# A change to a kernel

A Trainium2 kernel in raw Bass. Each change is traced through the code before it is run; then its result is given, and at the end why.

## The inputs

From the reference program:

~~~python
kernel_name = 'mk_conv_attn_hybrid_d4_conv_nhwc768_r4_341aa6'
~~~

The reference program's inputs, by name, type and shape:

~~~text
x: float32 [8, 16, 16, 192]
L0_conv_norm1_w: float32 [192]
L0_conv_norm1_b: float32 [192]
L0_conv_qkv_w: float32 [192, 576]
L0_conv_qkv_b: float32 [576]
L0_conv_proj_w: float32 [192, 192]
L0_conv_proj_b: float32 [192]
L0_conv_rel_pos_h: float32 [27, 16]
L0_conv_rel_pos_w: float32 [27, 16]
L0_conv_norm2_w: float32 [192]
L0_conv_norm2_b: float32 [192]
L0_conv_fc1_w: float32 [192, 768]
L0_conv_fc1_b: float32 [768]
L0_conv_fc2_w: float32 [768, 192]
L0_conv_fc2_b: float32 [192]
L1_conv_w1: float32 [2, 8, 24, 24]
L1_conv_w2: float32 [2, 8, 24, 24]
L1_conv_b1: float32 [2, 8, 24]
L1_conv_b2: float32 [2, 8, 24]
L2_attn_Wqkv: float32 [192, 576]
L2_attn_bqkv: float32 [576]
L2_attn_Wo: float32 [192, 192]
L2_attn_bo: float32 [192]
L2_attn_Wconv: float32 [12, 1, 33, 1]
L2_ffn_router_w: float32 [8, 192]
L2_ffn_w1: float32 [8, 512, 192]
L2_ffn_w2: float32 [8, 192, 512]
L3_attn_w_qkv: float32 [192, 576]
L3_attn_w_proj: float32 [192, 192]
L3_ffn_router_w: float32 [192, 8]
L3_ffn_w1: float32 [8, 192, 768]
L3_ffn_b1: float32 [8, 768]
L3_ffn_w2: float32 [8, 768, 192]
L3_ffn_b2: float32 [8, 192]
~~~

## The kernel

This version passes the check below. Parts that the changes do not touch are left out, as marked.

~~~python
import math
from contextlib import ExitStack, contextmanager
import concourse.bass as bass
from concourse import mybir
F32 = mybir.dt.float32
BF16 = mybir.dt.bfloat16
F16 = mybir.dt.float16
I32 = mybir.dt.int32
U32 = mybir.dt.uint32
ALU = mybir.AluOpType
ACT = mybir.ActivationFunctionType
AX = mybir.AxisListType
B, HH, WW, C = 8, 16, 16, 192
T = HH * WW
P = 128
NT = B * T // P
TI = T // P
NH, HD = 12, 16
# ... lines 19 to 22 left out
WQ = W0 // 2
EXT = T - W0
PADS = W0 - 4
# ... lines 26 to 33 left out
def free(ap, *dims):
    return bass.AP(tensor=ap.tensor, offset=ap.offset, ap=[list(ap.ap[0])] + [list(d) for d in dims])
def rows(ap, offset, *dims):
    return bass.AP(tensor=ap.tensor, offset=offset, ap=[list(d) for d in dims])
# ... lines 38 to 41 left out
    for (sem, _), value in zip(waits, values):
# ... lines 43 to 45 left out
class Stage:
    def __init__(self, nc, name):
        self.nc, self.name, self.ctx, self.used = nc, name, ExitStack(), []
    def __enter__(self):
        self.ctx.__enter__()
        return self
    def __exit__(self, *e):
        left = self.ctx.__exit__(*e)
        numbers = sorted(self.used)
        first = 0
        for k in range(1, len(numbers) + 1):
            if k == len(numbers) or numbers[k] != numbers[k - 1] + 1:
                self.nc.gpsimd.sem_clear(range(numbers[first], numbers[k - 1] + 1))
                first = k
        return left
    def sb(self, name, shape, dt=F32):
        return self.ctx.enter_context(self.nc.sbuf_tensor(f"{self.name}_{name}", shape, dt))
    def ps(self, name, shape=(P, 512), dt=F32):
        return self.ctx.enter_context(self.nc.psum_tensor(f"{self.name}_{name}", list(shape), dt))
    def sem(self, name):
        sem = self.ctx.enter_context(self.nc.semaphore(f"{self.name}_{name}"))
        self.used.append(sem.num)
        return sem
    def sems(self, names):
        return [self.sem(n) for n in names.split()]
    def block(self, drained=True):
        return self.ctx.enter_context(self.nc.Block(no_gpsimd_drain=not drained))
def carve(buf, **shapes):
    tiles, at = {}, 0
# ... lines 75 to 85 left out
        for dst, src in self.transfers:
# ... lines 87 to 91 left out
        self.nc, self.G, self.eps = st.nc, G, eps
# ... lines 93 to 95 left out
        self.parts_done, self.mv_done, self.pow_done, self.kept = st.sems("stat_parts stat_mv stat_pow stat_kept")
# ... lines 97 to 100 left out
        for sem, value in ready:
# ... lines 102 to 114 left out
    def __init__(self, st, G, weights=None, tiles=None):
        self.st, self.G, self.weights = st, G, weights
        self.xn, self.both = tiles or (st.sb("xn", [P, 2, TI, C]), st.sb("xT", [CH, 2, 2 * T]))
        self.xT = [self.both[:, :, u * T:(u + 1) * T] for u in range(2)]
        self.psT = [st.ps(f"psT{u}") for u in range(2)]
# ... lines 120 to 124 left out
            nc.vector.tensor_scalar(self.xn[:, u, t, :], self.G["X"][:, bass.ds(k, 1), :].rearrange("p a c -> p (a c)"),
                                    self.G["MEAN"][:, bass.ds(k, 1)], self.G["RSTD"][:, bass.ds(k, 1)],
                                    ALU.subtract, ALU.mult).then_inc(self.normed, 1)
# ... lines 128 to 133 left out
                mm = nc.tensor.transpose(ps[:, k, t * P:(t + 1) * P], self.xn[:, u, t, k * CH:(k + 1) * CH], self.G["ident"][:, :])
# ... lines 135 to 164 left out
    def __init__(self, st, G, name, prt, dims, n=2, dmas=1, rests=(), lasting=None):
        self.G, self.n, self.unit = G, n, 16 * dmas
# ... lines 167 to 204 left out
    return bass.AP(tensor=base.tensor, offset=base.offset, ap=[list(d) for d in dims])
# ... lines 206 to 210 left out
def opening(nc, G, x, w, w_conv, consts, lasting):
    with Stage(nc, "l0q") as st:
        ROWS = HB * WS
        late = carve(G["early1"], W=(CH, 2, 3 * C), KF0=(CH, 2, T), KF1=(CH, 2, T))
        W, KF = late["W"], (late["KF0"], late["KF1"])
# ... lines 216 to 230 left out
        ident_in, w_in, b_in, vb_in, tables_in, taps_in, first_in, kb_in, kb_out = st.sems("ident_in w_in b_in vb_in tables_in taps_in first_in kb_in kb_out")
# ... lines 232 to 236 left out
        block = st.block()
# ... lines 238 to 372 left out
                nc.tensor.matmul(psE[:, 0:P], G["ident"][:, :], G["ident"][:, :], start=True, stop=True)
# ... lines 374 to 389 left out
                nc.tensor.matmul(psR[:, :], G["ident"][0:CH, :], QF[:, 0, c % 4 * 2 * T:(c % 4 + 1) * 2 * T], start=True, stop=True)
# ... lines 391 to 504 left out
GQ = 4
HG = NH // GQ
MROW = 3
# ... lines 508 to 513 left out
        self.G, self.out = G, out
        self.XN = st.sb("XN", [P, NT, C])
        self.xT = [st.sb(f"xT{u}", [CH, 2, T]) for u in range(2)]
        self.psL = st.ps("psL")
        self.normed, self.turned, self.xT_done, self.l_mm = st.sems("normed turned xT_done l_mm")
        self.x_kept, self.x_out, self.xn_kept = st.sems("x_kept x_out xn_kept")
    def normalise(self, nc, i):
        G = self.G
        for k in range(TI * i, TI * (i + 1)):
            nc.vector.tensor_scalar(self.XN[:, k, :], G["X"][:, k, :], G["MEAN"][:, k:k + 1], G["RSTD"][:, k:k + 1], ALU.subtract, ALU.mult).then_inc(self.normed, 1)
# ... lines 524 to 528 left out
                mm = nc.tensor.transpose(ps[:, k, t * P:(t + 1) * P], self.XN[:, TI * i + t, k * CH:(k + 1) * CH], self.G["ident"][:, :])
# ... lines 530 to 545 left out
        X, xn = self.G["X"][:, tiles, :], self.G["xn3"]
# ... lines 547 to 561 left out
        M = [st.sb(f"M{k}", [MROW * GQ, W2], BF16) for k in range(2)]
# ... lines 563 to 568 left out
        V = G["VA"]
# ... lines 570 to 572 left out
        stack_in, rows_in = [st.sem(f"stack_in{k}") for k in range(ring)], [st.sem(f"rows_in{k}") for k in range(ring)]
        s_full, max_done, split, split_done, m_turned, m_copied = st.sems("s_full max_done split split_done m_turned m_copied")
        t_full, exp_done, av_done, o_copied, grouped, inverted, norm_done = st.sems("t_full exp_done av_done o_copied grouped inverted norm_done")
        o_turned, ot_done, y_full, x_added, ident_done, ones_done = st.sems("o_turned ot_done y_full x_added ident_done ones_done")
        block = st.block()
# ... lines 578 to 685 left out
                    mm = nc.tensor.transpose(psO[k % 2][:, c * P:(c + 1) * P], sums[k % 2][:, c * P:(c + 1) * P], G["ident"][:, :])
# ... lines 687 to 694 left out
                        mm = nc.tensor.transpose(ps[0:CH, c * P:(c + 1) * P], O[p % 2][:, c, a * CH:(a + 1) * CH], G["ident"][:, :])
# ... lines 696 to 713 left out
                nc.tensor.matmul(psS[0][:, 0:NH * 32], G["ident"][:, :], V[:, c, :, :].rearrange("p h d -> p (h d)"), start=True, stop=True)
# ... lines 715 to 826 left out
PKP = EXT * 2
# ... lines 828 to 845 left out
def window_attention(nc, G, w_out, transfers, lasting, mf):
    with Stage(nc, "l0a") as st:
# ... lines 848 to 857 left out
        M = [st.sb(f"M{k}", [MROW * GQ, W2], BF16) for k in range(2)]
# ... lines 859 to 864 left out
        VA, VE, VP = G["VA"], G["VE"], G["VP"]
# ... lines 866 to 868 left out
        stack_in, rows_in = [st.sem(f"stack_in{k}") for k in range(ring)], [st.sem(f"rows_in{k}") for k in range(ring)]
        s_full, max_done, split, split_done, m_turned, m_copied = st.sems("s_full max_done split split_done m_turned m_copied")
        t_full, exp_done, av_done, o_copied, grouped, inverted, norm_done = st.sems("t_full exp_done av_done o_copied grouped inverted norm_done")
# ... lines 872 to 874 left out
        block = st.block()
# ... lines 876 to 938 left out
                        nc.gpsimd.tensor_tensor(G["X"][:, :, :], G["X"][:, :, :], free(G["pb"][:, 0:1], [0, NT], [1, C]), ALU.add).then_inc(x_biased, 1)
# ... lines 940 to 943 left out
        def _(pe):
# ... lines 945 to 969 left out
            def turn_max(k):
# ... lines 971 to 977 left out
                for c in range(5):
                    n = PKP if c == 4 else WQ
                    at = W0 if c == 4 else A0[c // 2] + c % 2 * WQ
# ... lines 981 to 1029 left out
                    mm = nc.tensor.transpose(psO[k % 2][:, c * P:(c + 1) * P], sums[k % 2][:, c * P:(c + 1) * P], G["ident"][:, :])
# ... lines 1031 to 1038 left out
                        mm = nc.tensor.transpose(ps[0:CH, c * P:(c + 1) * P], O[p % 2][:, c, a * CH:(a + 1) * CH], G["ident"][:, :])
# ... lines 1040 to 1054 left out
                        nc.tensor.matmul(psB[:, 0:P], G["ident"][0:CH, :], G["QF"][:, 0, 0:P], start=True, stop=True)
# ... lines 1056 to 1122 left out
        def _(dve):
            dve.wait_ge(zeroed, 2)
            def maxima(n, s):
# ... lines 1126 to 1129 left out
                if j < 2:
                    mx = nc.vector.tensor_reduce(nmax[k % 2][0:WQ, 2 * j:2 * (j + 1), s], psS[item % 2][0:WQ, 0:2 * W0].rearrange("p (t k) -> p t k", t=2),
                                                 AX.X, ALU.max, negate=True)
                else:
                    mx = nc.vector.tensor_reduce(nmax[k % 2][0:PKP, 4:5, s], psS[item % 2][0:PKP, 0:PKP + PADS].rearrange("p (t k) -> p t k", t=1),
# ... lines 1135 to 1169 left out
        self.nc, self.G, self.st = st.nc, G, st
# ... lines 1171 to 1199 left out
        for W in (self.W1, self.W2):
            self.nc.gpsimd.tensor_scalar(W[:, :, 0, :], W[:, :, 2, :], -1.0, None, ALU.mult).then_inc(self.negated, 1)
    def constant_rows(self):
        R, V = CH + 1, self.nc.vector
# ... lines 1204 to 1226 left out
        for sem, value in ready:
# ... lines 1228 to 1252 left out
        V, std, var, rstd = self.nc.vector, self.std, self.var, self.rstd
# ... lines 1254 to 1276 left out
        self.nc, self.G = st.nc, G
        self.xn = G["spare_xn"].rearrange("p (t c) -> p t c", t=4)
        self.xT = G["spare_xT"].rearrange("p (k n) -> p k n", k=2)
# ... lines 1280 to 1297 left out
def l0_mlp(nc, G, w, gn, w_next, mf):
    with Stage(nc, "l0m") as st:
        NP, W2 = B // 2, 2 * T
        W1, b1, Wd, b2 = (G["mlp"][n] for n in ("W1", "b1", "W2", "b2"))
        xn, xT = [mf.xn, st.sb("xn1", [P, 4, 2 * P])], [mf.xT, st.sb("xT1", [P, 2, W2])]
        normed, turned, xT_done = mf.normed, mf.turned, mf.xT_done
        hT = [st.sb(f"hT{b}", [P, MF, W2]) for b in range(2)]
        psT = [st.ps(f"psT{k}") for k in range(2)]
        psH = [st.ps(f"psH{k}") for k in range(4)]
        psY = [st.ps(f"psY{k}") for k in range(2)]
        h_mm, h_done, y_full, x_added, x_biased = st.sems("h_mm h_done y_full x_added x_biased")
        xw_out, permuted, x_in = st.sems("xw_out permuted x_in")
# ... lines 1310 to 1376 left out
        def _(act):
# ... lines 1378 to 1381 left out
            def hidden(p):
                if p >= 2:
                    act.wait_ge(y_full, 2 * (p - 1))
                for m in range(MF):
                    act.wait_ge(h_mm, MF * p + m // 2 * 2 + 2)
                    nc.scalar.activation(hT[p % 2][:, m, :], psH[(MF * p + m) % 4][:, :], ACT.Gelu, bias=b1[:, m:m + 1]).then_inc(h_done, 1)
# ... lines 1388 to 1434 left out
def l1_afno(nc, G, w, consts, transfers, gn, lf):
    with Stage(nc, "l1") as st:
# ... lines 1437 to 1446 left out
        psY = [st.ps(f"psY{u}") for u in range(2)]
        psM, psV = st.ps("psM"), st.ps("psV")
        xs_done, = st.sems("xs_done")
        f_mm, f_done, z1_mm, r_done, c1_done, z2_mm, zb_mm, low_done, c2_done, lowb_done, cb_done, y_mm, x_done = st.sems(
            "f_mm f_done z1_mm r_done c1_done z2_mm zb_mm low_done c2_done lowb_done cb_done y_mm x_done")
        early = Early(st, transfers)
        xw_out, permuted, x_in = st.sems("xw_out permuted x_in")
# ... lines 1454 to 1598 left out
        def _(dve):
# ... lines 1600 to 1602 left out
            def hidden(i, a):
                u = i % 2
                dve.wait_ge(r_done, 2 * i + a + 1)
                if i >= 2:
                    dve.wait_ge(z2_mm, i - 1)
                    dve.wait_ge(zb_mm, i // 2)
                V.tensor_tensor(C1[0:CH, a, :, u * NF:(u + 1) * NF], by_part(UP[u][:, a, :]), by_part(DN[u][:, a, :]), ALU.subtract).then_inc(c1_done, 1)
# ... lines 1610 to 1662 left out
LM = 16
SEG = T // LM
NG = 2 * B
def landmark_tiles(G, buf, w, consts):
    t = G["marks"] = carve(buf, W=(CH, 2, 3 * C), Wo=(CH + 1, 2, C), bones=(CH, CH), vb=(P, C), qkb=(CH, 4), hm=(CH, HB),
                           RW=(CH, 2, E), ones=(P, P), desc=(P, E), tiles_at=(P, SLOT_TILES), before=(P, E, E), steps=(P, NT))
# ... lines 1669 to 1671 left out
class LandmarkFront:
# ... lines 1673 to 1711 left out
    def project(self, bank, i, m0, done):
        W, xT = self.G["marks"]["W"], self.xT[i % 2]
# ... lines 1714 to 1721 left out
    def project_values(self, bank, i):
        W, xT = self.G["marks"]["W"], self.xT[i % 2]
# ... lines 1724 to 1747 left out
def l2_features(nc, G, w, consts, transfers, lf):
    with Stage(nc, "l2p") as st:
# ... lines 1750 to 1756 left out
        psT = [st.ps(f"psT{u}") for u in range(2)]
# ... lines 1758 to 1766 left out
        ident = G["ident"]
# ... lines 1768 to 1898 left out
        def _(dve):
# ... lines 1900 to 1930 left out
            def kept(i):
# ... lines 1932 to 1957 left out
def l2_inverse(nc, G, consts, spare):
    with Stage(nc, "l2i") as st:
        hm, bones = (G["marks"][n] for n in ("hm", "bones"))
        K2L, K3, MB = G["K2L"], G["K3"], G["MB"]
        mx, den, inv, K3C = st.sb("mx", [CH, NG]), st.sb("den", [CH, NG]), st.sb("inv", [CH, NG]), st.sb("K3C", [CH, NG, LM])
        K2, K2T, V0 = (st.sb(n, [CH, NG, CH]) for n in ("K2", "K2T", "V0"))
        WIDE = CH + LM
        U, U2, D = *(st.sb(n, [CH, NG, WIDE]) for n in ("U", "U2")), spare
# ... lines 1966 to 2028 left out
        def _(dve):
# ... lines 2030 to 2073 left out
            for b in range(NBK):
                dve.wait_ge(mb_mm, b + 1)
                nc.vector.tensor_tensor(of_heads(MB[:, gs(b), :]), free(ps[b][0:CH, 0:1], [LM, GB], [0, HB], [1, LM]), masks(GB), ALU.mult).then_inc(mb_done, 1)
# ... lines 2077 to 2079 left out
SLOT_TILES = -(-(2 * B * T + E * (P - 1)) // (2 * P)) * 2
CAP = B * T // E
def route_transfers(G, w_router, transposed, constants_too):
    t, consts = G["marks"], G["consts"]
    out = [(t["RW"][:, k, :], rows(w_router, k * CH, [1, CH], [C, E]) if transposed else w_router[k * CH:(k + 1) * CH, :]) for k in range(2)]
    if constants_too:
# ... lines 2086 to 2092 stand in the diff
        D = 2
        if top == 2:
            XN = st.sb("XN", [P, NT, C])
            xT = [st.sb(f"xT{u}", [CH, 2, T]) for u in range(2)]
# ... lines 2097 to 2100 left out
        RW, ones, desc, tiles_at, before, steps_of = (G["marks"][n] for n in ("RW", "ones", "desc", "tiles_at", "before", "steps"))
        tri, onesb, earlier, count, token = (G[n] for n in ("tri", "onesb", "earlier", "count", "token"))
        grid = lambda name, dt=F32: st.sb(name, [P, NT, E], dt)
        Z, W, EQ, RK = grid("Z"), grid("W"), grid("EQ"), grid("RK")
# ... lines 2105 to 2107 left out
        m, mx, best, den, top_p, drop = (small(n) for n in ("m", "mx", "best", "den", "top_p", "drop"))
# ... lines 2109 to 2116 left out
        psI, psU, psP, psTab = (st.ps(n) for n in ("psI", "psU", "psP", "psTab"))
        if top == 2:
            psT, psL = [st.ps(f"psT{u}") for u in range(2)], st.ps("psL")
            psO, psY = [psU, psP], [psTab, st.ps("psY1")]
        else:
            psL = front.psL
        normed, turned, xT_done, l_mm, kept = st.sems("normed turned xT_done l_mm kept")
# ... lines 2124 to 2131 stand in the diff
        def _(sp):
            extra.sync(sp)
            if top == 2:
                sp.wait_ge(kept, 16 * B)
        @block.tensor
        def _(pe):
            def turn(i):
# ... lines 2139 to 2142 left out
                for t in range(TI):
                    for k in range(2):
                        mm = nc.tensor.transpose(ps[:, k, t * P:(t + 1) * P], XN[:, TI * i + t, k * CH:(k + 1) * CH], G["ident"][:, :])
                mm.then_inc(turned, 1)
            def logits(i):
                pe.wait_ge(xT_done, i + 1)
                for t in range(TI):
                    at = (TI * i + t) * E
                    for k in range(2):
                        mm = nc.tensor.matmul(psL[:, at:at + E], xT[i % 2][:, k, t * P:(t + 1) * P], RW[:, k, :], start=(k == 0), stop=(k == 1))
                mm.then_inc(l_mm, 1)
            def heads_out(i):
                if i >= D:
                    pe.wait_ge(o_done, i - D + 1)
                for a in range(2):
                    mm = nc.tensor.matmul(psO[i % D][0:CH, a * T:(a + 1) * T], G["MB"][:, 2 * i + a, :], G["K1T"][:, a, i * T:(i + 1) * T], start=True, stop=True)
                mm.then_inc(o_mm, 1)
            def project(i):
                pe.wait_ge(o_done, i + 1)
                if i >= D:
                    pe.wait_ge(x_done, i - D + 1)
                else:
                    pe.wait_ge(o_ones, D)
# ... lines 2166 to 2170 left out
            for i in range(B + lag + 1 if top == 2 else 0):
# ... lines 2172 to 2174 left out
                    project(i - 1)
                if lag <= i < B + lag:
# ... lines 2177 to 2182 stand in the diff
            pe.wait_ge(tot_done, 1)
            nc.tensor.matmul(psP[:, 0:NT * E], TT[:, :], earlier[:, 0:NT * E], start=False, stop=True)
            nc.tensor.matmul(psP[:, NT * E:NT * E + E], TT[:, :], earlier[:, NT * E:], start=True, stop=True).then_inc(pre_mm, 1)
# ... lines 2186 to 2203 stand in the diff
                    step[0] += 1
                    ins.then_inc(pool_chain, 1)
# ... lines 2206 to 2208 left out
                then(nc.gpsimd.tensor_tensor(te_cmp[:], free(tiles_at[:, 0:1], [1, SLOT_TILES], [0, E]), free(ends[:, 0:1], [0, SLOT_TILES], [1, E]), ALU.subtract))
                then(nc.gpsimd.tensor_scalar(te_cmp[:], te_cmp[:], 0.0, None, ALU.is_ge))
                for n in (E // 2, E // 4, E // 8):
                    then(nc.gpsimd.tensor_tensor(te_cmp[:, :, 0:n], te_cmp[:, :, 0:n], te_cmp[:, :, n:2 * n], ALU.add))
# ... lines 2213 to 2218 stand in the diff
                step = [0]
                def then(ins):
# ... lines 2221 to 2226 left out
                then(nc.gpsimd.tensor_tensor(GR[:, :], top_p[:, :], TG[:, :, 1], ALU.subtract))
                then(nc.gpsimd.tensor_scalar(GR[:, :], GR[:, :], PIECE, None, ALU.mult))
# ... lines 2229 to 2234 stand in the diff
                act.wait_ge(turned, i + 1)
                if i >= 2:
                    act.wait_ge(l_mm, i - 1)
                nc.scalar.activation(xT[i % 2][:, :, :], psT[i % 2][0:CH, :].rearrange("p (k n) -> p k n", k=2), ACT.Copy).then_inc(xT_done, 1)
                act.dma_start(rows(G["xn"], i * T * row, [row, P], [P * row, TI], [1, C]), XN[:, TI * i:TI * (i + 1), :]).then_inc(kept, 16)
            act.wait_ge(shifted, 1)
            nc.scalar.activation(flat(Z), flat(Z), ACT.Exp).then_inc(exp_done, 1)
        @block.vector
        def _(dve):
            def normalise(i):
                dve.wait_ge(stats.kept, i + 3)
                for k in range(TI * i, TI * (i + 1)):
                    nc.vector.tensor_scalar(XN[:, k, :], G["X"][:, k, :], G["MEAN"][:, k:k + 1], G["RSTD"][:, k:k + 1], ALU.subtract, ALU.mult).then_inc(normed, 1)
            def with_conv(i):
                dve.wait_ge(o_mm, i + 1)
                if i >= D:
                    dve.wait_ge(y_mm, i - D + 1)
                nc.vector.tensor_tensor(XO[i % D][0:CH], psO[i % D][0:CH, :].rearrange("p (a n) -> p a n", a=2), G["CV"][:, :, i * T:(i + 1) * T], ALU.add).then_inc(o_done, 1)
            def residual(i):
                X = G["X"][:, TI * i:TI * (i + 1), :]
                dve.wait_ge(y_mm, i + 1)
                nc.vector.tensor_tensor(X, psY[i % D][:, 0:TI * C].rearrange("p (t c) -> p t c", t=TI), X, ALU.add).then_inc(x_done, 1)
                stats.vector(nc, dve, i, i % 2, (x_done, i + 1))
            if top == 2:
                for k in range(D):
                    nc.vector.memset(XO[k][CH:, 0, :], 1.0).then_inc(o_ones, 1)
                for i in range(B + 2):
                    if i < B:
                        with_conv(i)
                    if 1 <= i < B + 1:
# ... lines 2265 to 2291 stand in the diff
                V.tensor_tensor(MT[:], W[:], over_e(m), ALU.is_equal).then_inc(picked, 1)
            V.tensor_tensor(Z[:], logits_of, over_e(mx), ALU.subtract).then_inc(shifted, 1)
            dve.wait_ge(tot_mm, 1)
# ... lines 2295 to 2300 stand in the diff
            ranks = psP[:, 0:NT * E].rearrange("p (t e) -> p t e", t=NT)
            dve.wait_ge(pre_mm, 1)
            if top == 2:
                link(V.tensor_tensor(over[:], free(psP[:, NT * E:NT * E + 1], [1, E], [0, NT]), free(steps_of[:, 0:1], [0, E], [1, NT]), ALU.is_gt))
                link(V.tensor_reduce(tl[:, :], over[:], AX.X, ALU.add))
                link(V.tensor_tensor(chosen[:], free(tl[:, 0:1], [0, E], [1, E]), before[:, :, :], ALU.mult))
                V.tensor_reduce(base[:, :], chosen[:], AX.X, ALU.add).then_inc(base_done, 1)
# ... lines 2308 to 2313 left out
            else:
# ... lines 2315 to 2319 left out
                link(V.tensor_tensor(SI[:, 0, :], best[:, :], drop[:, :], ALU.add))
            link(V.tensor_scalar(HI[:], SI[:], 7, None, ALU.arith_shift_right))
            link(V.tensor_scalar(LO[:], SI[:], P - 1, None, ALU.bitwise_and))
            n = top * NT
            V.tensor_tensor(OH[:], free(count[:, 0:1], [0, n], [1, TILES]), free(HI[:, 0, 0:1], [1, n], [0, TILES]), ALU.is_equal).then_inc(hot_done, 1)
# ... lines 2325 to 2333 stand in the diff
                    else:
                        dve.wait_ge(pieces_done, 1)
                        V.tensor_tensor(OHT[:].rearrange("p t (w n) -> p t w n", w=WAYS), free(OH[:, 0, 0:1], [TILES, NT], [0, WAYS], [1, TILES]), free(TG[:, 0, 0:1], [WAYS, NT], [1, WAYS], [0, TILES]), ALU.mult).then_inc(hot_done, 1)
            if top == 2:
# ... lines 2338 to 2341 left out
            if top == 2:
                V.tensor_copy(G["tab"][:, :], tab).then_inc(slots_done, 1)
                link(V.tensor_scalar(te[:, :], tab, 0.0, -1.0 - B * T, ALU.is_gt, ALU.mult))
                link(V.tensor_tensor(te[:, :], tab, te[:, :], ALU.add))
                V.tensor_scalar(G["token_at"][:, :], te[:, :], float(B * T), float(B * T - 1), ALU.add, ALU.min).then_inc(slots_done, 1)
# ... lines 2347 to 2354 left out
class ExpertWeights:
    def __init__(self, nc, G, w1t, w2t):
        self.nc, self.G, self.w1t, self.w2t = nc, G, w1t, w2t
    def __call__(self, st):
        self.w_in, = st.sems("w_in")
        return self
    def sync(self, sp):
        half = E * FI // 2
        for j in range(2):
            for p0, count, k, c0 in SPLIT:
                sp.dma_start(self.G["W1T"][p0:p0 + count, k, j * half:(j + 1) * half], rows(self.w1t, c0 * E * FI + j * half, [E * FI, count], [1, half])).then_inc(self.w_in, 16)
            m = E * FI // P // 2
            sp.dma_start(self.G["W2T"][:, j * m:(j + 1) * m, :], rows(self.w2t, j * half * C, [C, P], [P * C, m], [1, C])).then_inc(self.w_in, 16)
        sp.wait_ge(self.w_in, 16 * 8)
RING = 4
def slots_of_pairs(eng, slot):
# ... lines 2371 to 2373 left out
    with eng.Fori(0, pairs // RING - 1) as q:
        for s in range(RING):
            slot(q, s, lambda ahead: True)
    for s in range(RING):
        slot(pairs // RING - 1, s, lambda ahead: s + ahead < RING)
# ... lines 2379 to 2385 stand in the diff
        HT = [[st.sb(f"HT{b}{t}", [P, NM, P]) for t in range(2)] for b in range(2)]
        Y = [st.sb(f"Y{r}", [P, 2, C]) for r in range(RING)]
        psX, psY = st.ps("psX"), st.ps("psY")
        psH = [[st.ps(f"psH{b}{t}") for t in range(2)] for b in range(2)]
        psT = [st.ps(f"psT{t}") for t in range(2)]
        x_in, y_out = rows_in, rows_out
# ... lines 2392 to 2394 left out
        W, gk, den = st.sb("W", [P, NT, E]), [st.sb(f"gk{k}", [P, NT]) for k in range(2)], st.sb("den", [P, NT])
        chain, placed = st.sems("chain placed")
        early = Early(st, transfers)
        block = st.block(drained=False)
# ... lines 2399 to 2407 left out
        def _(pool):
            at = lambda table, k: bass.IndirectOffsetOnAxis(ap=table[:, k:k + 1], axis=0)
            def fetch(p):
                pool.wait_ge(xt_mm, p + 1)
                for t in range(2):
                    pool.indirect_dma_start(out=X[p % RING][:, t, :], out_offset=None, in_=G["xn"], in_offset=at(G["token_at"], 2 * p + t)).then_inc(x_in[p % RING], 16)
            def put(p):
                pool.wait_ge(y_done, p + 3)
                for t in range(2):
# ... lines 2417 to 2423 stand in the diff
                if p + RING < PAIRS:
                    fetch(p + RING)
                put(p)
                if 2 <= p < PAIRS - 2:
                    pool.wait_ge(y_out[(p - 2) % RING], 32 * ((p - 2) // RING + 1))
                    pool.sem_inc(y_free, 1)
        @block.tensor
# ... lines 2431 to 2436 stand in the diff
                pe.wait_ge(xt_done, p + 1)
                for t in range(2):
                    nc.tensor.transpose(psX[:, t * P:(t + 1) * P], X[s % RING][:, t, 0:P], G["ident"][:, :])
                nc.tensor.transpose(psX[halves[0], 2 * P:3 * P], X[s % RING][:, 0, P:], G["ident"][:, :])
                mm = nc.tensor.matmul(psX[halves[1], 2 * P:3 * P], X[s % RING][:, 1, P:], G["ident"][:, :], start=True, stop=True)
# ... lines 2442 to 2516 left out
            def link(ins):
                steps[0] += 1
                ins.then_inc(chain, 1)
                dve.wait_ge(chain, steps[0])
# ... lines 2521 to 2543 left out
class AllExperts:
    def __init__(self, nc, ctx, w1, w2):
# ... lines 2546 to 2549 left out
        self.a_in = [self.st.sem(f"a_in{e}") for e in range(E)]
        self.b_in = [self.st.sem(f"b_in{e}") for e in range(E)]
# ... lines 2552 to 2560 left out
            self.load_second(sp, e)
    def load_first(self, sp, e):
# ... lines 2563 to 2579 stand in the diff
        TC = CAP // P
        @block.sync
# ... lines 2582 to 2588 left out
        def _(pool):
            at = lambda table, k: bass.IndirectOffsetOnAxis(ap=table[:, k:k + 1], axis=0)
            def fetch(e):
                if e >= D:
                    pool.wait_ge(r_done, TC * (e - D + 1))
                for t in range(TC):
                    pool.indirect_dma_start(out=X[e % D][:, t, :], out_offset=None, in_=G["xn3"], in_offset=at(G["token_at"], TC * e + t)).then_inc(x_in[e % D], 16)
            def put(e):
                for t in range(TC):
# ... lines 2598 to 2606 stand in the diff
                put(e)
                if e + D < E:
                    fetch(e + D)
            for b in range(2):
                pool.wait_ge(r_out[b], 16 * TC * (E // 2))
        @block.tensor
        def _(pe):
            def turn(e):
                b = e % 2
                pe.wait_ge(x_in[e % D], (e // D + 1) * 16 * TC)
# ... lines 2617 to 2622 left out
            def hidden(e):
                b = e % 2
                pe.wait_ge(xt_done, e + 1)
                pe.wait_ge(weights.a_in[e], 16)
                for k2 in range(H3):
                    at = H3 * e + k2
                    if at >= 2:
                        pe.wait_ge(h_done, at - 1)
                    bank = psH[at % 2]
                    for h in range(2):
                        m = 2 * k2 + h
                        nc.tensor.matmul(bank[h][:, 0:CAP], W1[e][:, 0, m * P:(m + 1) * P], XT[b][:, 0, :], start=True, stop=False)
                    for h, half in ((0, slice(0, HALF)), (1, slice(HALF, P))):
                        m = 2 * k2 + h
                        mm = nc.tensor.matmul(bank[h][:, 0:CAP], W1[e][half, 1, m * P:(m + 1) * P], XT[b][half, 1, :], start=False, stop=True)
                    mm.then_inc(h_mm, 1)
            def result_of(e):
                b = e % 2
                pe.wait_ge(h_done, H3 * (e + 1))
                pe.wait_ge(weights.b_in[e], 16)
                for t in range(TC):
                    if e >= 1:
                        pe.wait_ge(z_done, TC * (e - 1) + t + 1)
# ... lines 2646 to 2654 stand in the diff
                if e + 2 < E:
                    turn(e + 2)
                result_of(e)
        @block.scalar
        def _(act):
            def hidden(e):
                b = e % 2
                act.wait_ge(weights.a_in[e], 16)
                if e >= 2:
                    act.wait_ge(y_mm, TC * (e - 1))
                for k2 in range(H3):
                    at = H3 * e + k2
                    act.wait_ge(h_mm, at + 1)
                    for h in range(2):
                        m = 2 * k2 + h
                        ge = nc.scalar.activation(HT[b][:, m, :], psH[at % 2][h][:, 0:CAP], ACT.Gelu_apprx_tanh, bias=b1[e][:, m:m + 1])
                    ge.then_inc(h_done, 1)
# ... lines 2672 to 2717 left out
def combined_inputs(nc, G, eps, rows_out):
    with Stage(nc, "l3p") as st:
        W, VA = G["full"]["W"], G["VA"]
        Y = [[st.sb(f"Y{i}{k}", [P, TI, C]) for k in range(2)] for i in range(B)]
        KF, QF = ([st.sb(f"{n}{u}", [CH, 2, T]) for u in range(2)] for n in ("KF", "QF"))
# ... lines 2723 to 2882 left out
class Network:
# ... lines 2884 to 2892 left out
    def sb(self, ctx, **shapes):
        for name, shape in shapes.items():
            self.G[name] = ctx.enter_context(self.nc.sbuf_tensor(name, list(shape), F32))
# ... lines 2896 to 2913 left out
        l0_mlp(self.nc, self.G, self.part("L0_conv_"), gn, self.part("L1_conv_"), mf)
    def fourier(self, gn, lf):
# ... lines 2916 to 2928 stand in the diff
        G["tile_expert"] = alloc("tile_expert", SLOT_TILES, I32)
        G["token_at"] = alloc("token_at", SLOT_TILES, U32)
        G["result_of"] = alloc("result_of", SLOT_TILES, U32)
        G["tab"] = self.tail.enter_context(self.nc.sbuf_tensor("tab", [P, SLOT_TILES], F32))
# ... lines 2933 to 2940 left out
    def full_attention(self, rows_out, front):
        with ExitStack() as ctx:
            G = dict(self.G, VA=ctx.enter_context(self.nc.sbuf_tensor("Vall3", [P, NT, NH, 32], F32)))
            combined_inputs(self.nc, G, 1e-5, rows_out)
            full_attention(self.nc, G, 1e-5, front)
    def one_expert(self, out, front):
        nc, G = self.nc, self.G
        with ExitStack() as ctx:
# ... lines 2949 to 2971 stand in the diff
                front = LastRouterFront(across, net.G, flat_out)
                net.full_attention(rows_out, front)
                net.one_expert(flat_out, front)
# ... lines 2975 to 2994 left out
~~~

## The check

Each version is built for the chip and then run in the instruction-level simulator with its race detector on. The run must end, and the outputs must be finite and agree with the reference within bounds. A version can fail by a data race, a semaphore race, a deadlock, NaN or inf, wrong values, a read of memory that it has not written, or a refusal by the build. The simulator fills memory that was never written with NaN and refuses most reads of bytes that still belong to an earlier tile.

## Change 1, to the kernel above

~~~diff
--- before.py
+++ after.py
@@ -2086,7 +2086,14 @@
         out += [(t[name], consts[name]) for name in ("ones", "desc", "tiles_at", "before", "steps")]
         out += [(G[name][:, :], consts[name]) for name in ("tri", "onesb", "earlier", "count", "token")]
     return out
-def route(nc, G, name, top, side, front=None):
+def spare_rows(G, n, width):
+    return [G["spare_xn"][:, u * 2 * width:(u + 1) * 2 * width].rearrange("p (t c) -> p t c", t=2) for u in range(n)]
+def gather_rows(nc, X, src, table, k, row_in):
+    nc.gpsimd.indirect_dma_start(out=X, out_offset=None, in_=src, in_offset=bass.IndirectOffsetOnAxis(ap=table[:, k:k + 1], axis=0)).then_inc(row_in, 16)
+def dense(nc, G, bank, n):
+    for c in range(n):
+        nc.tensor.matmul(bank[:, :], G["ident"][:, :], G["X"][:].rearrange("p t c -> p (t c)")[:, 0:512], start=True, stop=True)
+def route(nc, G, name, top, side, first_in, front=None):
     with Stage(nc, name) as st:
         TILES = SLOT_TILES if top == 2 else B * T // P
         row = C
@@ -2124,8 +2131,9 @@
         exp_done, probs, imp_mm, tot_mm, tot_done, pre_mm, hot_done, low_done, tab_mm, chain, slots_done = st.sems(
             "exp_done probs imp_mm tot_mm tot_done pre_mm hot_done low_done tab_mm chain slots_done")
         picked, shifted, top_done, pool_chain, pieces_done, tiles_done, base_done = st.sems("picked shifted top_done pool_chain pieces_done tiles_done base_done")
+        inverted = st.sem("inverted")
         extra = side(st)
-        block = st.block()
+        block = st.block(drained=False)
         flat = lambda g: g[:].rearrange("p t e -> p (t e)")
         logits_of = psL[:, 0:NT * E].rearrange("p (t e) -> p t e", t=NT)
         @block.sync
@@ -2177,6 +2185,8 @@
                     turn(i - lag)
                 if i >= lag + 1:
                     logits(i - lag - 1)
+            idle = psT[0] if top == 2 else psI
+            dense(nc, G, idle, top)
             pe.wait_ge(picked, 1)
             nc.tensor.matmul(psU[:, 0:P], flat(MT), onesb[:, :], start=True, stop=True).then_inc(tot_mm, 1)
             nc.tensor.matmul(psP[:, 0:NT * E], tri[:, :], flat(MT), start=True, stop=False)
@@ -2186,18 +2196,28 @@
             if top == 2:
                 pe.wait_ge(probs, 1)
                 nc.tensor.matmul(psI[:, 0:NT * E], ones[:, :], flat(Pb), start=True, stop=True).then_inc(imp_mm, 1)
+                dense(nc, G, idle, 8)
+                pe.wait_ge(low_done, 1)
+                dense(nc, G, idle, 3)
+            else:
+                dense(nc, G, idle, 6)
             pe.wait_ge(hot_done, 2)
             for k in range(top):
+                if k:
+                    dense(nc, G, idle, 3)
                 pe.wait_ge(low_done, k + 1)
                 for t in range(NT):
                     mm = nc.tensor.matmul(psTab[:, 0:WAYS * TILES], OL[k][:, t, :], OHT[:, k * NT + t, :], start=(k == 0 and t == 0), stop=(k == top - 1 and t == NT - 1))
             mm.then_inc(tab_mm, 1)
+            dense(nc, G, idle, 5)
         if top == 2:
             @block.gpsimd
             def _(pool):
                 stats.init(pool)
                 for i in range(B):
                     stats.gpsimd(nc, pool, i, i % 2)
+                pool.wait_ge(inverted, 1)
+                nc.gpsimd.tensor_tensor(Pb[:], Z[:], free(den[:, 0:1], [1, NT], [0, E]), ALU.mult).then_inc(probs, 1)
                 pool.wait_ge(base_done, 1)
                 step = [0]
                 def then(ins):
@@ -2213,6 +2233,11 @@
                 then(nc.gpsimd.tensor_scalar(te_cmp[:, :, 0], te_cmp[:, :, 0], float(E - 1), None, ALU.min))
                 nc.gpsimd.tensor_copy(G["tile_expert"][:, :], te_cmp[:, :, 0]).then_inc(tiles_done, 1)
                 pool.wait_ge(tiles_done, 1)
+                pool.wait_ge(probs, 1)
+                pool.wait_ge(kept, 16 * B)
+                pool.wait_ge(slots_done, 2)
+                for t, X in enumerate(spare_rows(G, 1, C)[0][:, t, :] for t in range(2)):
+                    gather_rows(nc, X, G["xn"], G["token_at"], t, first_in)
         else:
             @block.gpsimd
             def _(pool):
@@ -2229,6 +2254,11 @@
                 then(nc.gpsimd.tensor_copy(TG[:, :, 2], GR[:, :]))
                 then(nc.gpsimd.tensor_tensor(GR[:, :], GR[:, :], TG[:, :, 2], ALU.subtract))
                 nc.gpsimd.tensor_scalar(TG[:, :, 3], GR[:, :], PIECE, None, ALU.mult).then_inc(pieces_done, 1)
+                pool.wait_ge(front.x_kept, 16 * (B // 2))
+                pool.wait_ge(front.xn_kept, 16 * (B // 2))
+                pool.wait_ge(slots_done, 1)
+                for t, X in enumerate(spare_rows(G, 1, 2 * C)[0][:, t, :] for t in range(2)):
+                    gather_rows(nc, X, G["xn3"], G["token_at"], t, first_in)
         @block.scalar
         def _(act):
             for i in range(B if top == 2 else 0):
@@ -2265,27 +2295,30 @@
                         residual(i - 1)
                     if i >= 2:
                         normalise(i - 2)
-            dve.wait_ge(*((l_mm, B) if top == 2 else (front.l_mm, B)))
             steps = [0]
             def link(ins):
                 steps[0] += 1
                 ins.then_inc(chain, 1)
                 dve.wait_ge(chain, steps[0])
             V = nc.vector
-            over_e = lambda v: free(v[:, 0:1], [1, NT], [0, E])
-            over_t = lambda v: free(v[:, 0:1], [0, NT], [1, E])
-            link(V.tensor_reduce(mx[:, :], logits_of, AX.X, ALU.max))
-            src, src_max = logits_of, mx
-            for k in range(top):
-                if k:
-                    link(V.scalar_tensor_tensor(RK[:], M[k - 1][:], -3e38, logits_of, ALU.mult, ALU.add))
-                    link(V.tensor_reduce(best[:, :], RK[:], AX.X, ALU.max))
-                    src, src_max = RK[:], best
-                link(V.tensor_tensor(EQ[:], src, over_e(src_max), ALU.is_equal))
-                link(V.tensor_tensor(W[:], EQ[:], over_t(desc), ALU.mult))
-                link(V.tensor_reduce(m[:, :], W[:], AX.X, ALU.max))
-                if top == 2:
-                    link(V.tensor_tensor(M[k][:], W[:], over_e(m), ALU.is_equal))
+            over_e = lambda v, t0=0, n=NT: free(v[:, t0:t0 + 1], [1, n], [0, E])
+            over_t = lambda v, n=NT: free(v[:, 0:1], [0, n], [1, E])
+            for images in ((B - 2, B) if top == 2 else (B,)):
+                dve.wait_ge(l_mm if top == 2 else front.l_mm, images)
+                t0 = 0 if images != B or top == 1 else TI * (B - 2)
+                n, at = TI * images - t0, slice(t0, TI * images)
+                link(V.tensor_reduce(mx[:, at], logits_of[:, at], AX.X, ALU.max))
+                src, src_max = logits_of[:, at], mx
+                for k in range(top):
+                    if k:
+                        link(V.scalar_tensor_tensor(RK[:, at], M[k - 1][:, at], -3e38, logits_of[:, at], ALU.mult, ALU.add))
+                        link(V.tensor_reduce(best[:, at], RK[:, at], AX.X, ALU.max))
+                        src, src_max = RK[:, at], best
+                    link(V.tensor_tensor(EQ[:, at], src, over_e(src_max, t0, n), ALU.is_equal))
+                    link(V.tensor_tensor(W[:, at], EQ[:, at], over_t(desc, n), ALU.mult))
+                    link(V.tensor_reduce(m[:, at], W[:, at], AX.X, ALU.max))
+                    if top == 2:
+                        link(V.tensor_tensor(M[k][:, at], W[:, at], over_e(m, t0, n), ALU.is_equal))
             if top == 2:
                 V.tensor_tensor(MT[:], M[0][:], M[1][:], ALU.add).then_inc(picked, 1)
             else:
@@ -2295,6 +2328,8 @@
             V.tensor_copy(TT[:, :], psU[:, 0:P]).then_inc(tot_done, 1)
             dve.wait_ge(exp_done, 1)
             link(V.tensor_reduce(den[:, :], Z[:], AX.X, ALU.add))
+            if top == 2:
+                V.reciprocal(den[:, :], den[:, :]).then_inc(inverted, 1)
             if top == 1:
                 V.reciprocal(top_p[:, :], den[:, :]).then_inc(top_done, 1)
                 link(V.tensor_scalar(m[:, :], m[:, :], -float(CAP), float(CAP * E - 1), ALU.mult, ALU.add))
@@ -2325,9 +2360,6 @@
             for k in range(top):
                 V.tensor_tensor(OL[k][:], free(count[:, 0:1], [0, NT], [1, P]), free(LO[:, k, 0:1], [1, NT], [0, P]), ALU.is_equal).then_inc(low_done, 1)
                 if k == 0:
-                    if top == 2:
-                        link(V.reciprocal(den[:, :], den[:, :]))
-                        V.tensor_tensor(Pb[:], Z[:], over_e(den), ALU.mult).then_inc(probs, 1)
                     dve.wait_ge(hot_done, 1)
                     if top == 2:
                         V.tensor_tensor(OHT[:].rearrange("p (k t) n -> p k t n", k=top), OH[:].rearrange("p (k t) n -> p k t n", k=top), free(token[:, 0:1], [NT, top], [1, NT], [0, TILES]), ALU.mult).then_inc(hot_done, 1)
@@ -2379,7 +2411,7 @@
 def experts_any(nc, G, transfers, rows_in, rows_out):
     with Stage(nc, "l2e") as st:
         NM, PAIRS = FI // P, SLOT_TILES // 2
-        X = [st.sb(f"X{r}", [P, 2, C]) for r in range(RING)]
+        X = spare_rows(G, 2, C) + [st.sb(f"X{r}", [P, 2, C]) for r in range(2, RING)]
         XT = [st.sb(f"XT{b}", [P, 3, P]) for b in range(2)]
         H = [[st.sb(f"H{b}{t}", [P, FI]) for t in range(2)] for b in range(2)]
         W1R = [st.sb(f"W1R{b}", [P, FI]) for b in range(2)]
@@ -2417,7 +2449,7 @@
                     pool.indirect_dma_start(out=G["ys"], out_offset=at(G["result_of"], 2 * p + t), in_=Y[p % RING][:, t, :], in_offset=None,
                                             bounds_check=2 * B * T - 1, oob_is_err=False).then_inc(y_out[p % RING], 16)
             pool.sem_inc(y_free, RING)
-            for p in range(RING):
+            for p in range(1, RING):
                 fetch(p)
             pool.wait_ge(placed, 1)
             for p in range(PAIRS):
@@ -2431,6 +2463,7 @@
         def _(pe):
             for sem, k in ((xt_mm, RING), (xt_done, 1), (h_mm, 4), (h_done, 4), (ht_mm, 4), (ht_done, 2), (y_mm, 2), (y_done, 2)):
                 pe.sem_inc(sem, k)
+            dense(nc, G, psY, 3)
             def turn_tokens(q, s):
                 p = q * RING + s
                 pe.wait_ge(x_in[s % RING], (q + s // RING) * 32 + 32)
@@ -2563,17 +2596,17 @@
         sp.dma_start(self.A[e][:, :], self.w1[e]).then_inc(self.a_in[e], 16)
     def load_second(self, sp, e):
         sp.dma_start(self.B[e][:, :], self.w2[e]).then_inc(self.b_in[e], 16)
-def experts_each(nc, G, weights, out, front):
+def experts_each(nc, G, weights, out, x_in, front):
     with Stage(nc, "l3e") as st:
         two = lambda name, shape: [st.sb(f"{name}{b}", shape) for b in range(2)]
         D = 4
-        X = [st.sb(f"X{k}", [P, TI, 2 * C]) for k in range(D)]
+        X = spare_rows(G, 1, 2 * C) + [st.sb(f"X{k}", [P, TI, 2 * C]) for k in range(1, D)]
         XT, HT, Z, Y, R = two("XT", [P, 2, CAP]), two("HT", [P, MF, CAP]), two("Z", [P, TI, C]), two("Y", [P, TI, C]), two("R", [P, TI, C])
         gate, table = G["gate_at"], st.sb("table", [P, 1])
         W1, b1, W2, b2 = weights.W1, weights.b1, weights.W2, weights.b2
         psX, psY = [st.ps(f"psX{b}") for b in range(2)], [st.ps(f"psY{t}") for t in range(CAP // P)]
         psH = [[st.ps(f"psH{k}{h}") if (k, h) != (1, 1) else front.psL for h in range(2)] for k in range(2)]
-        x_in, r_out = [st.sem(f"x_in{k}") for k in range(D)], st.sems("r_out0 r_out1")
+        r_out = st.sems("r_out0 r_out1")
         xt_mm, xt_done, h_mm, h_done, y_mm, z_done, y_done, r_done = st.sems("xt_mm xt_done h_mm h_done y_mm z_done y_done r_done")
         H3 = MF // 2
         block = st.block()
@@ -2598,9 +2631,7 @@
                     pool.wait_ge(r_done, TC * e + t + 1)
                     pool.indirect_dma_start(out=out, out_offset=at(G["result_at"], TC * e + t), in_=R[e % 2][:, t, :], in_offset=None,
                                             bounds_check=B * T - 1, oob_is_err=False).then_inc(r_out[e % 2], 16)
-            pool.wait_ge(front.x_kept, 16 * (B // 2))
-            pool.wait_ge(front.xn_kept, 16 * (B // 2))
-            for e in range(D):
+            for e in range(1, D):
                 fetch(e)
             pool.wait_ge(front.x_out, 16 * (B // 2))
             for e in range(E):
@@ -2646,9 +2677,11 @@
                     for m in range(MF):
                         mm = nc.tensor.matmul(psY[t][:, 0:C], HT[b][:, m, t * P:(t + 1) * P], W2[e][:, m, :], start=(m == 0), stop=(m == MF - 1))
                     mm.then_inc(y_mm, 1)
+            dense(nc, G, psY[0], 3)
             turn(0)
+            dense(nc, G, psY[0], 2)
+            hidden(0)
             turn(1)
-            hidden(0)
             for e in range(E):
                 if e + 1 < E:
                     hidden(e + 1)
@@ -2916,13 +2949,13 @@
         G = self.G
         transfers = landmark_tiles(G, G["early0"], self.part("L2_attn_"), self.consts) + route_transfers(G, self.w["L2_ffn_router_w"], True, True)
         l1_afno(self.nc, G, self.part("L1_conv_"), self.consts, transfers, gn, lf)
-    def landmark_attention(self, lf):
+    def landmark_attention(self, lf, rows_in):
         nc, G, w = self.nc, self.G, self.part("L2_attn_")
         with ExitStack() as ctx:
             self.sb(ctx, K1T=(CH, 2, B * T), CV=(CH, 2, B * T), K3=(CH, NG, CH), K2L=(CH, NG, LM), MB=(CH, NG, CH))
             l2_features(nc, G, w, self.consts, full_tiles(G, G["early1"], self.w["L3_attn_w_qkv"], self.w["L3_attn_w_proj"]), lf)
             l2_inverse(nc, G, self.consts, carve(lf.toep.rearrange("p h n -> p (h n)"), D=(CH, NG, CH + LM))["D"])
-            route(nc, G, "l2r", 2, ExpertWeights(nc, G, self.w["w1t"], self.w["w2t"]))
+            route(nc, G, "l2r", 2, ExpertWeights(nc, G, self.w["w1t"], self.w["w2t"]), rows_in[0])
     def routing(self):
         G, alloc = self.G, lambda name, n, dt: self.ctx.enter_context(self.nc.sbuf_tensor(name, [P, n], dt))
         G["gates"] = [alloc(f"gate{k}", NT, F32) for k in range(2)]
@@ -2949,23 +2982,27 @@
             G["gate_at"] = ctx.enter_context(nc.sbuf_tensor("gate_at", [P, B * T // P], F32))
             G["result_at"] = ctx.enter_context(nc.sbuf_tensor("result_at", [P, B * T // P], U32))
             weights = AllExperts(nc, ctx, self.w["w13"], self.w["w23"])
-            route(nc, G, "l3r", 1, weights, front)
-            experts_each(nc, G, weights, out, front)
+            fetched = ctx.enter_context(Stage(nc, "l3x"))
+            x_in = [fetched.sem(f"x_in{k}") for k in range(4)]
+            route(nc, G, "l3r", 1, weights, x_in[0], front)
+            experts_each(nc, G, weights, out, x_in, front)
 def build(nc, w, consts, out):
     with ExitStack() as ctx:
         net = Network(nc, w, consts, ctx)
         mf = MlpFront(ctx.enter_context(Stage(nc, "l0f")), net.G)
         net.window_attention(mf)
         net.routing()
+        l2y = ExitStack()
+        between = l2y.enter_context(Stage(nc, "l2y"))
+        rows_in, rows_out = ([between.sem(f"{name}{r}") for r in range(RING)] for name in ("rows_in", "rows_out"))
         with Stage(nc, "l2g") as beyond:
             lf = LandmarkFront(beyond, net.G)
             with Stage(nc, "l1g") as across:
                 gn = FourierFront(across, net.G)
                 net.window_mlp(gn, mf)
                 net.fourier(gn, lf)
-            net.landmark_attention(lf)
-        with Stage(nc, "l2y") as between:
-            rows_in, rows_out = ([between.sem(f"{name}{r}") for r in range(RING)] for name in ("rows_in", "rows_out"))
+            net.landmark_attention(lf, rows_in)
+        with l2y:
             net.two_experts(rows_in, rows_out)
             with Stage(nc, "l3f") as across:
                 net.G["xn3"], flat_out = nc.dram_tensor("xn3", [B * T, 2 * C], F32).ap(), out.rearrange("b h w c -> (b h w) c")
~~~

### Trace

1. The hunks in order.
 - New helpers: `spare_rows` (views of `G["spare_xn"]`), `gather_rows` (an indirect DMA plus 16), `dense` (filler matmuls reading `G["ident"]` and 512 columns of `G["X"]`).
 - `route` gains `first_in` and `inverted`, and its block becomes `drained=False`.
 - PE of `route`: fillers into `psT[0]` (top 2) or `psI` (top 1).
 - Pool of `route`: `Pb` moves here from DVE, and the first gathers of the next stage are issued here.
 - DVE of `route`: top-k runs in two passes, on `l_mm` 6 and then 8. The reciprocal of `den` moves earlier.
 - `experts_any`: X0 and X1 become views, `fetch` starts at 1, fillers go into `psY`.
 - `experts_each`: X0 becomes a view, `x_in` is passed in, two waits move, `hidden(0)` precedes `turn(1)`, fillers go into `psY[0]`.
 - `build`: stage `l2y` opens earlier; in `one_expert`, stage `l3x` is new.

2. Does `spare_rows` fit? `mf.xn` splits `spare_xn` with t=4, and its partner `xn1` is [P, 4, 2*P], so the width is taken as 1024 floats. `spare_rows(G, 2, C)` ends at 2*2*192 = 768, and `spare_rows(G, 1, 2 * C)` also ends at 768. Both fit. The allocation line is left out, so its lifetime is not printed. `MlpFront` takes it from `net.G` in `build`.

3. Fillers in l2r: can they meet another engine on `psT[0]`? ACT reads `psT[i % 2]`, and image 6 is its last read of `psT[0]`. `logits(7)` waits `xT_done` 8, which follows that read on ACT, and the fillers come after `logits(7)`. `G["X"]` columns 0 to 511 lie in tiles 0 to 2, images 0 and 1. `project(7)` waits `x_done` 6, past both residuals. No printed line of l2r writes those tiles later. Closed. In l3r, `psI` has no other printed use when top is 1. In l2e and l3e the fillers only precede real PE writes with `start=True`, on the same queue.

4. Does moving `Pb` to Pool lose an order? DVE waits `exp_done`, links the reduce into `den`, then `V.reciprocal(...).then_inc(inverted, 1)`. Pool waits `inverted` 1, reads SBUF `Z` and `den`, and increments `probs`, for which PE waits. All operands are in SBUF, which Pool may access. Pool next waits `base_done`, set after `pre_mm`; PE issues that before waiting `probs`, so no cycle appears.

5. Is the early gather in l2r ordered? It reads `G["xn"]`, written by eight ACT DMAs of 16 each, and Pool waits `kept` 128, the full total. It reads `token_at`, whose write is the second increment of `slots_done`, and Pool waits 2. Two gathers bring `rows_in[0]` to 32. PE in l2e waits `x_in[0]` at 0*32 + 32 = 32. `fetch(4)` waits `xt_mm` 5, that is 4 preset plus the first turn, so X0 is read before reuse. The stage's `sem_clear` covers only `st.used`; `rows_in` belongs to `l2y`, so it survives. The undrained block end therefore leaves that count intact.

6. The l3r gather: Pool waits `x_kept` and `xn_kept` at 16*4 = 64, then `slots_done` 1. The top-1 lines that increment `slots_done` are left out, so which write that 1 covers cannot be read. CAP = 2048/8 = 256 and TC = 2, so columns 0 and 1 and 32 counts match `x_in[0]` in `turn(0)`. Positional arguments agree with both new signatures.

7. `hidden(0)` before `turn(1)` in l3e: it waits `xt_done` 1, which only needs `turn(0)`. From its third `at` it waits `h_done` from ACT. A cycle would require ACT to wait, before its own `hidden(0)`, for something that follows `turn(1)`. The printed ACT lines show only `hidden`; the callers are left out. No cycle is shown.

8. `l2y` entered through an ExitStack and closed by `with l2y:` exits once, after l2g. It holds only semaphores, so allocation order stays nested.

9. The two-pass top-k. First pass: images = 6, t0 = 0, n = 12, tiles 0 to 11. Second: images = 8, t0 = 12, n = 4, tiles 12 to 15. Together they cover all 16, and the slices of `mx`, `EQ`, `W`, `RK` and `M` match the broadcasts. The indices are sound.

10. What orders the first pass against PE? `dve.wait_ge(l_mm ..., images)` passes at 6. `V.tensor_reduce(mx[:, at], logits_of[:, at], ...)` then reads `psL`, as do the first `EQ` and the later `scalar_tensor_tensor`. PE has yet to run `logits(6)` and `logits(7)`, writing `psL[:, at:at + E]` at columns 96 to 127 with E = 8. `psL` is one tile of [P, 512] fp32, exactly one 2 KiB bank, and both engines cover all the quadrants.

11. Could another wait hold PE back? `logits(i)` waits only `xT_done` i + 1. That comes from ACT, which needs `turned`, fed by `normalise`. DVE issues `normalise(7)` immediately before the first pass. PE can thus turn image 7 and write images 6 and 7 while DVE runs its chain of linked operations on `psL`. No semaphore from DVE's reads goes to PE before these writes; `picked` is waited for only afterwards. The replaced line waited for `l_mm` B before any read.

12. Do disjoint columns make it safe? The Trainium skill's PSUM page says a TensorE write and a VectorE read in one bank and quadrant collide even at different columns, and that the guard must be by bank. The `start=True` clears touch only bits, so under a byte-only view the values would stay right. The danger is the bank conflict.

13. Ranking: the copied indices, gathers and semaphore counts hold where printed. The unordered access to the `psL` bank is the one printed fault. It arises at the end of the image loop in every l2r run, with a chain of DVE reads spanning the last two `logits` calls. The forecast is a reported PSUM bank conflict between PE and DVE; the remaining doubt is whether disjoint columns are reported.

Verdict before the run: it fails with a data race (chance of passing: 42 in 100).

### Result

The version failed with a data race.

~~~text
PsumBankConflict: PSUM bank conflict (core 0): DVE READ(l2r_psL) and the earlier PE WRITE(l2r_psL) both use PSUM bank 6, partitions 0-31, and nothing orders them: the earlier instruction is PE instruction #3286 and engine DVE is only synchronized with PE instructions through #3278.
Prior Instruction I-7855 :  PE Matmult out=[dt.float32@l2r_psL_set+104:[[512, 128], [1, 8]]] in=[dt.float32@early0_set+1842:[[2896, 96], [1, 8]], dt.float32@l2r_xT0_set+384:[[512, 96], [1, 128]]] start_tensor_calc=False stop_tensor_calc=True tile_size=(128, 128) tile_position=(0, 0)  update:S[l2r_l_mm]++1
Current Instruction I-8149 : DVE TensorReduce wait:S[l2r_l_mm]>=6 out=[dt.float32@l2r_mx_set:[[16, 128], [1, 12]]] in=[dt.float32@l2r_psL_set:[[512, 128], [8, 12], [1, 8]]] op=AluOpType.max axis=AxisListType.X  update:S[l2r_chain]++1
~~~

## Trying a fix

Steps 10 to 12 found this: TensorReduce I-8149 waits `l_mm` 6, while Matmult I-7855 writes `psL` column 104, tile 13, image 6, in bank 6. Images 6 and 7 need another bank. `psI` is unused in the printed lines until `probs`, so the early pass survives.

~~~diff
--- before.py
+++ after.py
@@ -2137,4 +2137,5 @@
         flat = lambda g: g[:].rearrange("p t e -> p (t e)")
         logits_of = psL[:, 0:NT * E].rearrange("p (t e) -> p t e", t=NT)
+        late_of = psI[:, 0:NT * E].rearrange("p (t e) -> p t e", t=NT)
         @block.sync
         def _(sp):
@@ -2158,5 +2159,5 @@
                     at = (TI * i + t) * E
                     for k in range(2):
-                        mm = nc.tensor.matmul(psL[:, at:at + E], xT[i % 2][:, k, t * P:(t + 1) * P], RW[:, k, :], start=(k == 0), stop=(k == 1))
+                        mm = nc.tensor.matmul((psL if i < B - 2 else psI)[:, at:at + E], xT[i % 2][:, k, t * P:(t + 1) * P], RW[:, k, :], start=(k == 0), stop=(k == 1))
                 mm.then_inc(l_mm, 1)
             def heads_out(i):
@@ -2308,9 +2309,10 @@
                 t0 = 0 if images != B or top == 1 else TI * (B - 2)
                 n, at = TI * images - t0, slice(t0, TI * images)
-                link(V.tensor_reduce(mx[:, at], logits_of[:, at], AX.X, ALU.max))
-                src, src_max = logits_of[:, at], mx
+                part = (late_of if t0 else logits_of)[:, at]
+                link(V.tensor_reduce(mx[:, at], part, AX.X, ALU.max))
+                src, src_max = part, mx
                 for k in range(top):
                     if k:
-                        link(V.scalar_tensor_tensor(RK[:, at], M[k - 1][:, at], -3e38, logits_of[:, at], ALU.mult, ALU.add))
+                        link(V.scalar_tensor_tensor(RK[:, at], M[k - 1][:, at], -3e38, part, ALU.mult, ALU.add))
                         link(V.tensor_reduce(best[:, at], RK[:, at], AX.X, ALU.max))
                         src, src_max = RK[:, at], best
@@ -2324,5 +2326,10 @@
             else:
                 V.tensor_tensor(MT[:], W[:], over_e(m), ALU.is_equal).then_inc(picked, 1)
-            V.tensor_tensor(Z[:], logits_of, over_e(mx), ALU.subtract).then_inc(shifted, 1)
+            if top == 2:
+                cut = TI * (B - 2)
+                link(V.tensor_tensor(Z[:, 0:cut], logits_of[:, 0:cut], over_e(mx, 0, cut), ALU.subtract))
+                V.tensor_tensor(Z[:, cut:NT], late_of[:, cut:NT], over_e(mx, cut, NT - cut), ALU.subtract).then_inc(shifted, 1)
+            else:
+                V.tensor_tensor(Z[:], logits_of, over_e(mx), ALU.subtract).then_inc(shifted, 1)
             dve.wait_ge(tot_mm, 1)
             V.tensor_copy(TT[:, :], psU[:, 0:P]).then_inc(tot_done, 1)
~~~

After `l_mm` 6 PE writes no more of `psL`, and DVE reads `psI` only after `l_mm` 8. The importance matmul reuses `psI` after `probs`, which follows the reads of both parts through `shifted`, `exp_done` and `inverted`. No bank is added. What remains is a left-out line that uses `psI` or the whole of `logits_of`, and a second fault behind the first, such as the lifetime of `spare_xn`; both weigh less than the closed conflict. Chance of passing: 77 in 100.

The patched version passed the check.

The run confirms that images 6 and 7 can go to `psI` with no other fault reported; the patched version was not run on a chip. This is a cure that keeps the early pass. Its price is one more linked DVE operation, as `Z` is filled in two parts. Waiting for `l_mm` `B` would also do, without the early pass.

## Why change 1 failed

Engines are kept apart by PSUM bank and quadrant, not by address: the Trainium skill's PSUM page gives that rule. Before the change, DVE waited for `l_mm` to reach `B` before it read any logits.

By that page a chip would be harmed whenever the two accesses overlap in time: it raises `PSUM_COLLISION`, and colliding reads mostly return wrong data.

The trace in hindsight. Steps 10 to 12 decided it, and they hold. The message bears out step 10's E = 8 (12 tiles are 96 columns) and settles the doubt in step 13: disjoint columns are reported.

Step 10 speaks of `logits(6)` as yet to run at the first read, where the message lists its last matmul as the earlier instruction; what matters is that nothing orders the two. Step 2 took the width of 1024 from the partner tile, as the allocation is left out. Steps 3, 5, 6 and 7 rested in part on left-out lines: the real `psY` writes of `l2e`, the increments of `xt_mm`, the top-1 `slots_done`, and the `xt_done` and ACT callers. The patched version keeps those places and passed, which settles them for the simulator.

To carry over. When a wait is lowered so that a consumer may start on part of a PSUM tile, check whether the producer still writes any columns of the same bank and quadrant with nothing that orders those writes and the reads; disjoint columns do not order the two engines.
